# RWKV time mixing multiplied by a top-4 mixture-of-experts, plus residual

A Trainium2 kernel in raw Bass, and a series of changes to it. Each change is traced through the code, then its result is given.

The kernel normalises 2048 token rows, projects them for the RWKV recurrence and routes each row to four of sixteen experts; raw semaphores order all engines. Routed rows are packed into units of 256. For each unit GpSimd gathers rows, Tensor transposes and multiplies, Scalar applies Silu and empties PSUM, Vector's `hidden` forms the gated product, and GpSimd scatters results to `y_rows`. Units 0 to `FIRST - 1` always run, further pairs run under `optional`, and the last two have their own tail addressed through `low`. Vector weaves eight `wkv` pieces, four units each, between its `hidden` calls, then sums the four slots, multiplies by the RWKV result and, in `residual`, adds `x`, which Sync has reloaded into the storage of `kT`.

## The inputs

The reference program's inputs, by name, type and shape:

~~~text
L0_attn_hidden: float32 [4, 512, 256]
L0_attn_time_decay: float32 [256]
L0_attn_time_first: float32 [256]
L0_attn_time_mix_key: float32 [1, 1, 256]
L0_attn_time_mix_value: float32 [1, 1, 256]
L0_attn_time_mix_receptance: float32 [1, 1, 256]
L0_attn_Wk: float32 [256, 256]
L0_attn_Wv: float32 [256, 256]
L0_attn_Wr: float32 [256, 256]
L0_attn_Wo: float32 [256, 256]
L0_ffn_w_router: float32 [16, 256]
L0_ffn_w_gate: float32 [16, 256, 256]
L0_ffn_w_up: float32 [16, 256, 256]
L0_ffn_w_down: float32 [16, 256, 256]
~~~

## The kernel

This version passes the check below. Parts that the changes do not touch are left out, as marked.

~~~python
import concourse.bass as bass
from concourse import mybir
from contextlib import ExitStack
BATCH, SEQ, D = 4, 512, 256
E, TOPK = 16, 4
P = 128
C = D // P
TOK = BATCH * SEQ
T = TOK // P
TB = SEQ // P
ROWS = TOK * TOPK
UNIT = 2 * P
NEED = ROWS // UNIT
FIRST = NEED + 1
BLOCKS = -(-(E - 2) // 2)
NP = FIRST + 2 * BLOCKS
NT = 2 * NP
HALF = NEED // (BATCH * C)
LN_EPS = 1e-5
NEG_INF = -1e38
assert NEED % 2 == 0 and HALF == 4 and C == 2
def rwkv_times_moe(nc, x_in, vec_in, wkT_in, wvT_in, wrT_in, woT_in, wrouT_in, wgu_in, wd_in, out):
    f32, i32 = mybir.dt.float32, mybir.dt.int32
    f16 = mybir.dt.float16
    ALU = mybir.AluOpType
    ACT = mybir.ActivationFunctionType
    X = mybir.AxisListType.X
    xn_rows = nc.dram_tensor("xn_rows", [TOK, D], f32, kind="Internal").ap()
    y_rows = nc.dram_tensor("y_rows", [ROWS, D], f32, kind="Internal").ap()
    x_v = x_in.rearrange("b (t p) d -> p b t d", p=P)
    out_order = lambda a: a.rearrange("b (t p) d -> p (b t) d", p=P)
    out_v = out_order(out)
    xn_v = xn_rows.rearrange("(b t p) d -> p b t d", p=P, t=TB)
    y_v = y_rows.rearrange("(s t p) d -> p t s d", p=P, t=T)
    ctx = ExitStack()
    with ctx:
        def sb(name, shape, dt=f32):
            return ctx.enter_context(nc.sbuf_tensor(name, shape, dt))
        def sem(name):
            return ctx.enter_context(nc.semaphore(name))
        wdn = sb("wdn", [P, C, E, D])
        rows = sb("rows", [P, TOPK * T * D])
        y4 = rows[:, :].rearrange("p (s t n) -> p t s n", t=T, s=TOPK)
        wgu = rows[:, (TOPK - 1) * T * D:(TOPK - 1) * T * D + 2 * C * 2 * D].rearrange("p (b c n) -> p b c n", b=2, c=C)
        kT = sb("kT", [P, C, TOK])
        vT = sb("vT", [P, C, TOK])
        rT = sb("rT", [P, C, TOK])
        woT = sb("woT", [P, C, D])
        ident = sb("ident", [P, P])
        vec = sb("vec", [P, 5 * C])
        decay = sb("decay", [P, C])
        tok_idx = sb("tok_idx", [P, NT], i32)
        dst_idx = sb("dst_idx", [P, NT], i32)
        unit_expert = sb("unit_expert", [1, NP], i32)
        used = sb("used", [1, 6], i32)
        slot_done = sb("slot_done", [1, 2 * (TOPK - 1)], i32)
        coef4 = sb("coef4", [P, T, TOPK])
        XG = 4
        LAG = 6
        e_idx = sb("e_idx", [P, 2 * LAG], i32)
        XNT = C * BATCH * (SEQ + 1)
        MIXN = C * SEQ
        arena = sb("arena", [P, XNT + 6 * MIXN + 3 * C * D])
        at = [0]
        def carve(n):
            at[0] += n
            return arena[:, at[0] - n:at[0]]
# ... lines 68 to 90 left out
        LATE = 7 * D - P // 2
        late = sb("late", [P, LATE])
        lgT = vT[0:E, 1, :].rearrange("e (b s) -> e b s", b=BATCH)
        scr_of, scr_at, scr_end = [rows[:, 0:T * D]], [0], [T * D]
        def scratch(*shape):
            n = 1
            for s in shape:
                n *= s
            v = scr_of[0][:, scr_at[0]:scr_at[0] + n]
            scr_at[0] += n
            assert scr_at[0] <= scr_end[0]
            if len(shape) == 1:
                return v
            names = "abc"[:len(shape)]
            return v.rearrange(f"p ({' '.join(names)}) -> p {' '.join(names)}", **dict(zip(names, shape)))
        stats = scratch(T, 6)
        mv = scratch(T, 2)
        veps, rstd, nbias = (scratch(T) for _ in range(3))
        mhalf = scratch(TB)
        cgt = scratch(T)
        gt, eq, pre, pos, lg = (scratch(T, E) for _ in range(5))
        ntile, base_row, ones16 = (scratch(E) for _ in range(3))
        ntilei = scratch(E).bitcast(i32)
        m8, k8 = (scratch(T, 8) for _ in range(2))
        ntr = scratch(E).bitcast(i32)
        posi, prowi = (scratch(T, TOPK).bitcast(i32) for _ in range(2))
        before, ones = (scratch(P // 2).bitcast(f16) for _ in range(2))
        tdiag, tcol, ended = scratch(E)[0:E], scratch(1)[0:E], scratch(NT // 2).bitcast(f16)[0:E, 0:NP]
        scr_of[0], scr_at[0], scr_end[0] = late, 0, LATE
        prob, slot, keep, z = (scratch(T, E) for _ in range(4))
        sel_flat = scratch(T * E // 2).bitcast(f16)
        sel = sel_flat.rearrange("p (t e) -> p t e", t=T)
        rsum, rinv, wsum, winv = (scratch(T) for _ in range(4))
        ptile, prow = scratch(T * TOPK // 2).bitcast(f16), scratch(T, TOPK)
        val = scratch(2, T)
        iota_row = scratch(P)
        iota16 = scratch(P // 2).bitcast(f16)
        iota_rows16 = scratch(NT // 2).bitcast(f16)
        unmix = scratch(3 * C)
        srow = scratch(TOPK)
        padv = scratch(1)
        padt = scratch(NT)
        endi, endp = scratch(TOPK)[0:1].bitcast(i32), scratch(2, TOPK - 1)[0:1].bitcast(i32)
        tend = scratch(E)
        behind, endf = scratch(TOPK - 1), scratch(TOPK)[0:1]
        dve_slots = lambda t: 2 + t % 2
        RING = 4
        ohA = sb("ohA", [P, RING, TOPK, NT], f16)
        ohB = sb("ohB", [P, RING, TOPK, P], f16)
        late_prod, eqs = (mix[0][w].rearrange("p c (u n) -> p (c u) n", n=TOPK * E) for w in range(2))
        wsel, coef = (mix[0][2][:, 0, n * T * E:(n + 1) * T * E].rearrange("p (t n) -> p t n", t=T) for n in range(2))
        flat_ohA = ohA[:, :, :, :].rearrange("p r s n -> p (r s n)").bitcast(f32)
        signed, token, odd, high = (flat_ohA[:, n * NT:(n + 1) * NT] for n in range(4))
        xre = [kT[:, n % C, (n // C) * SEQ:(n // C + 1) * SEQ].rearrange("p (t n) -> p t n", n=D) for n in range(T // 2)]
        ps = ctx.enter_context(nc.psum_tensor("ps", [P, 8, 512], f32))
        B_XT, B_G, B_HT, B_Y, B_R = 0, 1, 5, 6, 7
        XT_BANK, Y_BANK = [B_XT, B_HT], [B_Y, B_R]
        LAST_Y_BANK = [(Y_BANK[FIRST % 2], B_XT), (Y_BANK[(FIRST - 1) % 2], B_HT)]
        XN_BANK = [(B_XT, B_Y), (B_HT, B_G + 3)]
        S_BANK = [B_G, B_G + 1, B_G + 2, B_G + 3, B_XT, B_HT, B_R, B_Y]
        ADDED, SUMMED, QUARTERS = range(4), range(4, T // 2), 4
        logits = ps[:, B_R, 0:T * E].rearrange("p (t e) -> p t e", t=T)
        LG_BANK = [B_G, B_G + 1, B_G, B_G + 2]
        prefix = ps[:, B_Y, 0:(T + 1) * E].rearrange("p (t e) -> p t e", t=T + 1)
        totals = prefix[:, T, :]
        table = [ps[:, B_HT, 0:NT], ps[:, B_XT, 0:NT]]
        x_in_s = [sem(f"x_in{b}") for b in range(BATCH)]
        route_in, proj_in, wo_in = sem("route_in"), sem("proj_in"), sem("wo_in")
        wgu_loaded, wdn_in = [sem(f"wgu_loaded{i}") for i in range(2)], sem("wdn_in")
        xn_stored = sem("xn_stored")
        consts = sem("consts")
        N_CONSTS = 14
        var_ready, rstd_ready, nbias_ready = sem("var_ready"), sem("rstd_ready"), sem("nbias_ready")
        lg_psum, lg_ready, lg_copied = sem("lg_psum"), sem("lg_ready"), sem("lg_copied")
        unmix_ready, shift_ready = sem("unmix_ready"), sem("shift_ready")
        xn_ready = [sem(f"xn_ready{b}") for b in range(BATCH)]
        xnt_psum, xnt_ready = sem("xnt_psum"), sem("xnt_ready")
        zcol = sem("zcol")
        mix_ready = sem("mix_ready")
        decay_ready = sem("decay_ready")
        proj_psum, proj_out = sem("proj_psum"), sem("proj_out")
        logits_ready, z_ready, ez_ready = sem("logits_ready"), sem("z_ready"), sem("ez_ready")
        sel_ready, count_ready = sem("sel_ready"), sem("count_ready")
        digits_ready = sem("digits_ready")
        ohA_ready, ohB_ready, oh_used = sem("ohA_ready"), sem("ohB_ready"), sem("oh_used")
        slots_known, weights_ready = sem("slots_known"), sem("weights_ready")
        ended_ready, ended_psum, experts_ready = sem("ended_ready"), sem("ended_psum"), sem("experts_ready")
        index_ready, dst_ready = sem("index_ready"), sem("dst_ready")
        pool_turn, ei_ready = sem("pool_turn"), sem("ei_ready")
        xg_in = [sem(f"xg_in{i}") for i in range(XG)]
        y_out = [sem(f"y_out{i}") for i in range(2)]
        xt_psum, xt_ready = sem("xt_psum"), sem("xt_ready")
        gate_psum, up_psum, sg_ready, h_ready = sem("gate_psum"), sem("up_psum"), sem("sg_ready"), sem("h_ready")
        y_psum, y_ready = sem("y_psum"), sem("y_ready")
        last_y_psum, last_y_ready = sem("last_y_psum"), sem("last_y_ready")
        args_ready, exps_ready = sem("args_ready"), sem("exps_ready")
        wkv_ready = sem("wkv_ready")
# ... lines 188 to 195 left out
        def wait(eng, s, value):
            if not isinstance(value, int) or value > 0:
                eng.wait_ge(s, value)
        def units_used(eng):
            return (eng.value_load(used[0:1, 0:1], min_val=NEED // 2, max_val=NP // 2),
                    eng.value_load(used[0:1, 1:2], min_val=FIRST - LAG, max_val=NP - LAG))
        def optional(eng, blocks, body):
            def level(k):
                if k < BLOCKS:
                    with eng.If(blocks > NEED // 2 + k):
                        body(FIRST + 2 * k)
                        body(FIRST + 2 * k + 1)
                        level(k + 1)
            level(0)
        block = ctx.enter_context(nc.Block())
        @block.sync
        def _(sp):
# ... lines 213 to 220 left out
            def reload(b):
                sp.wait_ge(wkv_ready, C * (b + 1))
                for n in range(C * b, C * (b + 1)):
                    sp.dma_start(xre[n], out_order(x_in)[:, 2 * n:2 * n + 2, :]).then_inc(xre_in, 16)
            reload(0)
            halves = lambda a: a.rearrange("b s d -> (b s) d")[0:len(ADDED) * 2 * P]
            sp.dma_start(halves(out), halves(x_in)).then_inc(x_in_out, 16)
            reload(1)
            reload(2)
            counts = [sp.value_load(slot_done[0:1, n:n + 1], min_val=1, max_val=32 * (NP // 2 + 1))
                      for n in range(2 * (TOPK - 1))]
            scattered = [sp.value_load(used[0:1, 3 + par:4 + par], min_val=32 * (NEED // 2), max_val=32 * (NP // 2 + 1))
                         for par in range(2)]
            for s in range(TOPK - 1):
# ... lines 235 to 253 left out
            sp.wait_ge(out_added, 16 * len(ADDED))
        @block.gpsimd
        def _(pool):
            done = [0]
            def link(ins):
                done[0] += 1
                ins.then_inc(pool_step, 1)
                pool.wait_ge(pool_step, done[0])
            link(pool.memset(ident[:, :], 0.0))
            pool.affine_select(out=ident[:, :], in_=ident[:, :], compare_op=ALU.not_equal, fill=1.0,
                               base=0, pattern=[[-1, P]], channel_multiplier=1).then_inc(consts, 1)
            pool.memset(mhalf, -0.5).then_inc(consts, 1)
            link(pool.memset(keep, 1.0))
            pool.memset(keep[:, :, 0:1], 0.0).then_inc(consts, 1)
            pool.memset(ones, 1.0).then_inc(consts, 1)
            pool.memset(ones16, 1.0).then_inc(consts, 1)
            link(pool.memset(before, 1.0))
            pool.affine_select(out=before, in_=before, compare_op=ALU.is_gt, fill=0.0,
                               base=0, pattern=[[1, P]], channel_multiplier=-1).then_inc(consts, 1)
            for dst, pattern, base, chan in ((iota_row, [[1, P]], 0, 0), (iota16, [[1, P]], 0, 0),
                                             (iota_rows16, [[P, NT]], 0, 0),
                                             (srow, [[1, TOPK]], 1, 0), (behind, [[2, TOPK - 1]], -2 * (TOPK - 1), 0), (padv, [[1, 1]], ROWS + 1, 1),
                                             (val[:, 0, :], [[P, T]], 1, 1), (val[:, 1, :], [[-P, T]], -1, -1)):
                pool.iota(dst, pattern, base=base, channel_multiplier=chan,
                          allow_small_or_imprecise_dtypes=True).then_inc(consts, 1)
            pool.wait_ge(consts, N_CONSTS)
            for b in range(BATCH):
                t = slice(b * TB, (b + 1) * TB)
                pool.wait_ge(var_ready, b + 1)
                link(pool.tensor_scalar(veps[:, t], mv[:, t, 1], LN_EPS, None, ALU.add))
                pool.tensor_tensor(rstd[:, t], veps[:, t], mhalf, ALU.pow).then_inc(rstd_ready, 1)
            pool.wait_ge(digits_ready, 1)
            for t in range(T):
                if t >= RING:
                    pool.wait_ge(oh_used, t - RING + 1)
                for s in range(dve_slots(t), TOPK):
                    ins = pool.tensor_scalar(ohB[:, t % RING, s], iota_row, prow[:, t, s:s + 1], val[:, 1 - s % 2, t:t + 1],
                                             ALU.is_equal, ALU.mult)
                ins.then_inc(ohB_ready, 1)
            pool.wait_ge(index_ready, 1)
            pool.wait_ge(xn_stored, 16 * BATCH)
            pool.wait_ge(mix_ready, 2 * 3)
            def wait_alone(s, value):
                wait(pool, s, value)
                if not isinstance(value, int):
                    pool.sem_inc(pool_turn, 1)
            def gather(i):
                wait(pool, xt_psum, i - XG + 1)
                for j in range(2):
                    pool.indirect_dma_start(out=xg[i % XG][:, j, :], out_offset=None, in_=xn_rows,
                                            in_offset=bass.IndirectOffsetOnAxis(ap=tok_idx[:, 2 * i + j:2 * i + j + 1], axis=0)
                                            ).then_inc(xg_in[i % XG], 16)
            def scatter(i, par, idx, n):
                wait_alone(y_ready, i + 1)
                for j in range(2):
                    pool.indirect_dma_start(out=y_rows, in_=ysb[:, par, j, :], in_offset=None,
                                            out_offset=bass.IndirectOffsetOnAxis(ap=idx[:, n + j:n + j + 1], axis=0),
                                            bounds_check=last_row, oob_is_err=False).then_inc(y_out[par], 16)
            last_row = pool.to_reg(ROWS - 1)
            def step(i):
                gather(i)
                if i == LAG:
                    pool.wait_ge(dst_ready, 1)
                if i >= LAG:
                    scatter(i - LAG, (i - LAG) % 2, dst_idx, 2 * (i - LAG))
            for i in range(FIRST):
                if i == 2:
                    pool.wait_ge(mix_ready, BATCH * 3)
                step(i)
            pool.wait_ge(slots_known, 3)
            blocks, low = units_used(pool)
            optional(pool, blocks, step)
            first = pool.value_load(used[0:1, 2:3], min_val=2 * (FIRST - LAG), max_val=2 * (NP - LAG))
            pool.tensor_copy(e_idx[:, :], dst_idx[:, bass.ds(first, 2 * LAG)]).then_inc(ei_ready, 1)
            pool.wait_ge(ei_ready, 1)
            for n in range(LAG - 2):
                scatter(low + n, (FIRST - LAG + n) % 2, e_idx, 2 * n)
            for n in range(2):
                for j in range(2):
                    pool.wait_ge(last_y_ready, 2 * n + j + 1)
                    column = 2 * (LAG - 2 + n) + j
                    pool.indirect_dma_start(out=y_rows, in_=ysb[:, (FIRST + n) % 2, j, :], in_offset=None,
                                            out_offset=bass.IndirectOffsetOnAxis(ap=e_idx[:, column:column + 1], axis=0),
                                            bounds_check=last_row, oob_is_err=False).then_inc(y_out[(FIRST + n) % 2], 16)
            pool.wait_ge(x_in_out, 16)
            for n in ADDED:
# ... lines 340 to 342 left out
        def _(act):
# ... lines 344 to 347 left out
            def load_expert(i):
                wait(act, up_psum, i - 1)
                expert = act.value_load(unit_expert[0:1, i:i + 1], min_val=0, max_val=E - 1)
                act.dma_start(wgu[:, i % 2].rearrange("p c n -> p (c n)"),
                              wgu_in[bass.ds(expert, 1)].rearrange("a p n -> p (a n)")).then_inc(wgu_loaded[i % 2], 16)
            def normalise(b):
                act.wait_ge(nbias_ready, b + 1)
                for t in range(b * TB, (b + 1) * TB):
                    nc.scalar.activation(x_sb[:, t, :], x_sb[:, t, :], ACT.Identity,
                                         bias=nbias[:, t:t + 1], scale=rstd[:, t:t + 1]).then_inc(xn_ready[b], 1)
            def evac_xnt(b):
                for c in range(C):
                    act.wait_ge(xnt_psum, C * b + c + 1)
                    nc.scalar.copy(xnT[:, c, b, 1:SEQ + 1], ps[:, XN_BANK[b % 2][c], :]).then_inc(xnt_ready, 1)
# ... lines 362 to 386 left out
            for b in range(BATCH):
                for w in range(3):
# ... lines 389 to 404 left out
                    if b == 2 and w == 2:
                        act.wait_ge(experts_ready, 1)
                        load_expert(0)
                        load_expert(1)
            def next_expert(i, blocks=None):
                if i < FIRST:
                    load_expert(i)
                else:
                    with act.If(blocks > NEED // 2 + (i - FIRST) // 2):
                        load_expert(i)
            def evac_x(i):
                act.wait_ge(xt_psum, i + 1)
                wait(act, up_psum, i - 1)
                nc.scalar.copy(xTg[:, i % 2].rearrange("p c t -> p (c t)"), ps[:, XT_BANK[i % 2], :]).then_inc(xt_ready, 1)
            def silu(i, par):
                act.wait_ge(gate_psum, i + 1)
                wait(act, h_ready, i - 1)
                nc.scalar.activation(sg[:, par], ps[:, B_G + 2 * par, :], ACT.Silu).then_inc(sg_ready, 1)
            def evac_y(i, par, scattered):
                act.wait_ge(y_psum, i + 1)
                wait(act, y_out[par], scattered)
                nc.scalar.copy(ysb[:, par].rearrange("p j n -> p (j n)"), ps[:, Y_BANK[par], :]).then_inc(y_ready, 1)
            def step(i, blocks=None):
                evac_x(i)
                if i > 0:
                    if i <= NEED and (i - 1) % HALF == 1:
                        piece = (i - 1) // HALF
                        act.wait_ge(args_ready, piece + 1)
                        nc.scalar.activation(args, args, ACT.Exp).then_inc(exps_ready, 1)
                    silu(i - 1, (i - 1) % 2)
                    if i + 1 < NP:
                        next_expert(i + 1, blocks)
                if i > 1:
                    evac_y(i - 2, i % 2, 32 * ((i - 2) // 2))
# ... lines 439 to 445 left out
            for n, (par, column) in enumerate(((FIRST % 2, 5), ((FIRST - 1) % 2, 4))):
                act.wait_ge(y_out[par], act.value_load(used[0:1, column:column + 1], min_val=32 * (NEED // 2 - 1), max_val=32 * (NP // 2)))
                for j in range(2):
                    act.wait_ge(last_y_psum, 2 * n + j + 1)
# ... lines 450 to 455 left out
        def _(pe):
            def product(dst, lhsT, rhs):
                for c in range(C):
                    ins = nc.tensor.matmul(dst, lhsT(c), rhs(c), start=(c == 0), stop=(c == C - 1))
                return ins
            def transpose_xn(b):
                for c in range(C):
                    wait(pe, xnt_ready, C * (b - 2) + c + 1)
                    for t in range(TB):
                        if c == 0:
                            pe.wait_ge(xn_ready[b], t + 1)
                        ins = nc.tensor.transpose(ps[:, XN_BANK[b % 2][c], t * P:(t + 1) * P],
                                                  x_sb[:, b * TB + t, c * P:(c + 1) * P], ident[:, :])
                    ins.then_inc(xnt_psum, 1)
            def route(b):
                pe.wait_ge(xnt_ready, C * (b + 1))
                if b == 2:
                    pe.wait_ge(lg_ready, 1)
                product(ps[0:E, LG_BANK[b], :], lambda c: wrou[:, c, :], lambda c: xnT[:, c, b, 1:SEQ + 1]).then_inc(lg_psum, 1)
            def logits_back(b):
                pe.wait_ge(lg_ready, b + 1)
                if b > 0:
                    pe.wait_ge(lg_copied, b)
                for t in range(TB):
                    ins = nc.tensor.transpose(logits[:, b * TB + t, :], lgT[:, b, t * P:(t + 1) * P], ident[0:E, 0:E])
                ins.then_inc(logits_ready, 1)
            pe.wait_ge(consts, N_CONSTS)
            transpose_xn(0)
            transpose_xn(1)
# ... lines 485 to 494 left out
            pe.wait_ge(proj_in, 16 * 3)
            def project(b, between=lambda n: None):
                for w in range(3):
                    pe.wait_ge(mix_ready, b * 3 + w + 1)
                    for c in range(C):
                        n = (b * 3 + w) * C + c
                        wait(pe, proj_out, n - 3)
                        product(ps[:, B_G + n % 4, :], lambda h: wT[w][:, h, c * P:(c + 1) * P],
                                lambda h: mix[b % 2][w][:, h, :]).then_inc(proj_psum, 1)
                        between(w * C + c)
            def count_rows(b):
                pe.wait_ge(sel_ready, b + 1)
                for t in range(b * TB, (b + 1) * TB):
                    later = T - t
                    nc.tensor.matmul(prefix[:, t + 1:, :], ones, sel[:, t, :].unsqueeze(1).to_broadcast([P, later, E]),
                                     start=(t == 0), stop=False)
                    ins = nc.tensor.matmul(prefix[:, t, :], before, sel[:, t, :], start=False, stop=(t == T - 1))
                if b == BATCH - 1:
                    ins.then_inc(count_ready, 1)
            def between0(n):
                if n == 0:
                    logits_back(BATCH - 1)
                    count_rows(0)
                    count_rows(1)
                if n == 1:
                    count_rows(2)
                if n == 2:
                    count_rows(3)
            def count_ended():
                pe.wait_ge(ended_ready, 1)
                nc.tensor.matmul(ps[0:1, B_R, 0:NP], ones[0:E, 0:1], ended, start=True, stop=True).then_inc(ended_psum, 1)
# ... lines 526 to 541 left out
            def transpose_x(i):
                pe.wait_ge(xg_in[i % XG], 32 * (i // XG + 1))
                wait(pe, xt_ready, i - 1)
                for c in range(C):
                    for j in range(2):
                        ins = nc.tensor.transpose(ps[:, XT_BANK[i % 2], (c * 2 + j) * P:(c * 2 + j + 1) * P],
                                                  xg[i % XG][:, j, c * P:(c + 1) * P], ident[:, :])
                ins.then_inc(xt_psum, 1)
            def gate_up(i, par, loads):
                pe.wait_ge(xt_ready, i + 1)
                pe.wait_ge(wgu_loaded[par], loads)
                for half, free, done in ((0, sg_ready, gate_psum), (1, h_ready, up_psum)):
                    wait(pe, free, i - 1)
                    for h in range(C):
                        at_n = half * D + h * P
                        ins = product(ps[:, B_G + 2 * par + half, h * UNIT:(h + 1) * UNIT],
                                      lambda c: wgu[:, par, c, at_n:at_n + P],
                                      lambda c: xTg[:, par, c, :])
                    ins.then_inc(done, 1)
            def down_tile(bank, j, par, expert):
                return product(ps[:, bank, j * D:(j + 1) * D], lambda h: hT[:, par, h, j * P:(j + 1) * P],
                               lambda h: wdn[:, h, bass.ds(expert, 1), :].rearrange("p a n -> p (a n)"))
            def down(i, par, expert):
                pe.wait_ge(h_ready, i + 1)
                wait(pe, y_ready, i - 1)
                down_tile(Y_BANK[par], 0, par, expert)
                down_tile(Y_BANK[par], 1, par, expert).then_inc(y_psum, 1)
            def down_last(n, i, par, expert):
                pe.wait_ge(h_ready, i + 1)
                wait(pe, y_ready, i - 1)
                for j in range(2):
                    down_tile(LAST_Y_BANK[n][j], j, par, expert).then_inc(last_y_psum, 1)
            def expert_of(i):
                return pe.value_load(unit_expert[0:1, bass.ds(i, 1)], min_val=0, max_val=E - 1)
            def step(i):
                transpose_x(i)
                if i > 0:
                    gate_up(i - 1, (i - 1) % 2, 16 * ((i - 1) // 2 + 1))
                if i == 2:
                    pe.wait_ge(wdn_in, 16)
                if i > 1:
                    down(i - 2, i % 2, expert_of(i - 2))
            pe.wait_ge(experts_ready, 1)
            for i in range(FIRST):
                if i == 1:
                    pe.wait_ge(proj_out, BATCH * 3 * C)
                step(i)
            blocks, low = units_used(pe)
            optional(pe, blocks, step)
            gate_up(low + LAG - 1, (FIRST - 1) % 2, 16 * blocks + 16)
            down_last(0, low + LAG - 2, FIRST % 2, expert_of(low + LAG - 2))
            down_last(1, low + LAG - 1, (FIRST - 1) % 2, expert_of(low + LAG - 1))
            pe.wait_ge(wo_in, 16)
            pe.wait_ge(wkv_ready, C * BATCH)
            for n in range(T // 2):
# ... lines 597 to 599 left out
                for j in range(2):
                    t = 2 * n + j
                    ins = product(ps[:, S_BANK[n], j * D:(j + 1) * D], lambda c: rT[:, c, t * P:(t + 1) * P],
                                  lambda c: woT[:, c, :])
                ins.then_inc(s_psum, 1)
        @block.vector
        def _(dve):
            V = nc.vector
            done = [0]
            def link(ins):
                done[0] += 1
                ins.then_inc(dve_step, 1)
                dve.wait_ge(dve_step, done[0])
            def inner(a, n=E):
                return a.unsqueeze(2).to_broadcast([a.shape[0], a.shape[1], n])
# ... lines 615 to 639 left out
            def mixed(b, w):
                dve.wait_ge(shift_ready, b * 3 + w + 1)
                for c in range(C):
                    ins = V.scalar_tensor_tensor(out=mix[b % 2][w][:, c, :], in0=xnT[:, c, b, 1:SEQ + 1],
                                                 scalar=vec[:, (2 + w) * C + c:(2 + w) * C + c + 1],
                                                 in1=mix[b % 2][w][:, c, :], op0=ALU.mult, op1=ALU.add)
                ins.then_inc(mix_ready, 1)
            flat = lambda a: a.rearrange("p a b -> p (a b)")
            def evac_logits(b):
                dve.wait_ge(lg_psum, b + 1)
                V.tensor_copy(lgT[:, b, :], ps[0:E, LG_BANK[b], :]).then_inc(lg_ready, 1)
            def choose(b):
# ... lines 652 to 666 left out
                V.tensor_tensor(sel[:, tt], gt[:, tt], eq[:, tt], ALU.add).then_inc(sel_ready, 1)
            dve.wait_ge(consts, N_CONSTS)
            dve.wait_ge(decay_ready, 1)
            V.tensor_scalar(decay[:, :], decay[:, :], -1.0, None, ALU.mult)
            evac_logits(0)
            mixed(0, 0)
# ... lines 673 to 683 left out
            dve.wait_ge(count_ready, 1)
            link(V.tensor_scalar(ntilei, totals, float(UNIT - 1), None, ALU.add))
            link(V.tensor_scalar(ntr, ntilei, UNIT - 1, None, ALU.bitwise_and))
            link(V.tensor_tensor(ntile, ntilei, ntr, ALU.subtract))
            link(V.tensor_tensor_scan(tend, ones16, ntile, 0.0, ALU.mult, ALU.add))
            link(V.scalar_tensor_tensor(out=base_row, in0=tend, scalar=1.0, in1=ntile, op0=ALU.add, op1=ALU.subtract))
            link(V.tensor_tensor(pos, prefix[:, 0:T, :], base_row.unsqueeze(1).to_broadcast([P, T, E]), ALU.add))
            link(V.tensor_tensor(pos, pos, sel, ALU.mult))
            for t in range(T):
                ins = V.max(k8[:, t, :], pos[:, t, :])
            link(ins)
            link(V.tensor_scalar(posi, k8[:, :, 0:TOPK], -1.0, None, ALU.add))
            link(V.tensor_scalar(prowi, posi, P - 1, None, ALU.bitwise_and))
            V.tensor_copy(prow, prowi)
            V.tensor_tensor(ptile.rearrange("p (t s) -> p t s", t=T), posi, prowi, ALU.subtract).then_inc(digits_ready, 1)
            eq4 = eqs.rearrange("p t (s e) -> p t s e", s=TOPK)
            by_slot = lambda a: a.unsqueeze(2).to_broadcast([P, T, TOPK, E])
            def row_weights():
                dve.wait_ge(ez_ready, 1)
                dve.wait_ge(proj_psum, (BATCH - 1) * 3 * C)
                V.tensor_reduce(rsum, prob, X, ALU.add)
                link(V.tensor_tensor_scan(flat(slot), flat(keep), flat(sel), 0.0, ALU.mult, ALU.add))
                V.tensor_tensor(slot, slot, sel, ALU.mult)
                link(V.reciprocal(rinv, rsum))
                V.tensor_tensor(eq4, by_slot(slot), srow.unsqueeze(1).unsqueeze(3).to_broadcast([P, T, TOPK, E]), ALU.is_equal)
                link(V.tensor_tensor(prob, prob, inner(rinv), ALU.mult))
                link(V.tensor_tensor(wsel, prob, sel, ALU.mult))
                link(V.tensor_reduce(wsum, wsel, X, ALU.add))
                link(V.reciprocal(winv, wsum))
                link(V.tensor_tensor(coef, wsel, inner(winv), ALU.mult))
                late4 = late_prod.rearrange("p t (s e) -> p t s e", s=TOPK)
                link(V.tensor_tensor(late4, eq4, by_slot(coef), ALU.mult))
                V.tensor_reduce(coef4[:, :, :], late4, X, ALU.add).then_inc(weights_ready, 1)
            def ended_before():
                link(V.tensor_tensor(tdiag, tend[0:E, :], ident[0:E, 0:E], ALU.mult))
                link(V.tensor_reduce(tcol, tdiag, X, ALU.add))
                V.tensor_scalar(ended, iota_row[0:E, 0:NP], float(UNIT), tcol, ALU.mult, ALU.is_ge).then_inc(ended_ready, 1)
            def slots_done():
                link(V.tensor_scalar(endf, tend[0:1, E - TOPK:E], 1.0 / P, None, ALU.mult))
                link(V.scalar_tensor_tensor(out=endf[:, 0:TOPK - 1], in0=behind[0:1, :], scalar=endf[:, TOPK - 1:TOPK],
                                            in1=endf[:, 0:TOPK - 1], op0=ALU.add, op1=ALU.min))
                link(V.tensor_copy(endi, endf))
                link(V.tensor_scalar(used[:, 0:1], endi[:, TOPK - 1:TOPK], 2, None, ALU.logical_shift_right))
                V.tensor_scalar(used[:, 3:4], used[:, 0:1], 32, 32, ALU.mult, ALU.add)
                V.tensor_scalar(used[:, 4:5], used[:, 0:1], 32, None, ALU.mult)
                V.tensor_scalar(used[:, 5:6], used[:, 0:1], 32, -32, ALU.mult, ALU.add)
                link(V.tensor_scalar(used[:, 1:2], used[:, 0:1], 2, 1 - LAG, ALU.mult, ALU.add))
                V.tensor_scalar(used[:, 2:3], used[:, 1:2], 2, None, ALU.mult).then_inc(slots_known, 1)
                for par, more in ((0, 2), (1, 0)):
                    link(V.tensor_scalar(endp[:, par, :], endi[:, 0:TOPK - 1], more, None, ALU.add))
                    link(V.tensor_scalar(endp[:, par, :], endp[:, par, :], 2, None, ALU.logical_shift_right))
                    V.tensor_scalar(slot_done.rearrange("p (s a) -> p a s", a=2)[:, par, :], endp[:, par, :], 5, None,
                                    ALU.logical_shift_left).then_inc(slots_known, 1)
            def expert_of_units():
                dve.wait_ge(ended_psum, 1)
                V.tensor_scalar(unit_expert[:, :], ps[0:1, B_R, 0:NP], float(E - 1), None, ALU.min).then_inc(experts_ready, 1)
            dve.wait_ge(digits_ready, 1)
            MIX_AT = {0: (1, 0), 2: (1, 1), 4: (1, 2), 6: (2, 0), 8: (2, 1), 9: (2, 2), 11: (3, 0), 13: (3, 1)}
            for t in range(T):
                if t in MIX_AT:
                    mixed(*MIX_AT[t])
                if t == 6:
                    ended_before()
# ... lines 747 to 764 left out
            link(V.scalar_tensor_tensor(out=token[:, :], in0=signed[:, :], scalar=-1.0, in1=signed[:, :], op0=ALU.mult, op1=ALU.max))
            link(V.tensor_scalar(dst_idx[:, :], token[:, :], -1.0, None, ALU.add))
            V.tensor_scalar(tok_idx[:, :], dst_idx[:, :], TOK - 1, None, ALU.bitwise_and).then_inc(index_ready, 1)
            mixed(3, 2)
            V.tensor_scalar(padt, signed[:, :], 0.0, padv, ALU.is_equal, ALU.mult)
            link(V.tensor_scalar(odd[:, :], signed[:, :], 0.0, float(TOK), ALU.is_lt, ALU.mult))
            V.scalar_tensor_tensor(out=token[:, :], in0=token[:, :], scalar=-1.0, in1=padt, op0=ALU.add, op1=ALU.add)
# ... lines 772 to 774 left out
            row_weights()
            def hidden(i, par):
                dve.wait_ge(sg_ready, i + 1)
                dve.wait_ge(up_psum, i + 1)
                wait(dve, y_psum, i - 1)
                V.tensor_tensor(hT[:, par].rearrange("p h t -> p (h t)"), sg[:, par], ps[:, B_G + 2 * par + 1, :],
                                ALU.mult).then_inc(h_ready, 1)
            def wkv(o, c, part):
                piece = o * C + c
                cols = slice(o * SEQ, (o + 1) * SEQ)
                k, v, r = kT[:, c, cols], vT[:, c, cols], rT[:, c, cols]
                w, first = decay[:, c:c + 1], vec[:, C + c:C + c + 1]
                m_old, m_new = mrun[:, 0:SEQ], mrun[:, 1:SEQ + 1]
                e_keep, e_new, o_keep, o_new = (args[:, a, :] for a in range(4))
                H = SEQ // 2
                if part == 0:
                    V.memset(mrun[:, 0:1], NEG_INF)
                    V.memset(num[:, 0:1], 0.0)
                    V.memset(den[:, 0:1], 0.0)
                    link(V.tensor_tensor_scan(m_new, w.to_broadcast([P, SEQ]), k, NEG_INF, ALU.add, ALU.max))
                elif part == 1:
                    V.scalar_tensor_tensor(out=e_keep, in0=m_old, scalar=w, in1=m_new, op0=ALU.add, op1=ALU.subtract)
                    V.tensor_tensor(e_new, k, m_new, ALU.subtract)
                    link(V.scalar_tensor_tensor(out=ta, in0=k, scalar=first, in1=m_old, op0=ALU.add, op1=ALU.max))
                elif part == 2:
                    V.tensor_tensor(o_keep, m_old, ta, ALU.subtract)
                    V.scalar_tensor_tensor(out=o_new, in0=k, scalar=first, in1=ta, op0=ALU.add,
                                           op1=ALU.subtract).then_inc(args_ready, 1)
                elif part == 3:
                    dve.wait_ge(exps_ready, piece + 1)
                    link(V.tensor_tensor(tb, e_new, v, ALU.mult))
                    link(V.tensor_tensor_scan(num[:, 1:SEQ + 1], e_keep, tb, 0.0, ALU.mult, ALU.add))
                elif part == 4:
                    V.tensor_tensor_scan(den[:, 1:SEQ + 1], e_keep, e_new, 0.0, ALU.mult, ALU.add)
                    V.tensor_tensor(ta, o_new, v, ALU.mult)
                    link(V.tensor_tensor(tb, o_keep, num[:, 0:SEQ], ALU.mult))
                elif part == 5:
                    V.tensor_tensor(ta, ta, tb, ALU.add)
                    link(V.tensor_tensor(o_keep, o_keep, den[:, 0:SEQ], ALU.mult))
                elif part == 6:
                    link(V.tensor_tensor(o_keep, o_keep, o_new, ALU.add))
                elif part == 7:
                    V.reciprocal(o_keep[:, 0:H], o_keep[:, 0:H])
                elif part == 8:
                    link(V.reciprocal(o_keep[:, H:SEQ], o_keep[:, H:SEQ]))
                elif part == 9:
                    link(V.tensor_tensor(ta, ta, o_keep, ALU.mult))
                    V.tensor_tensor(r, ta, r, ALU.mult).then_inc(wkv_ready, 1)
                    dve.wait_ge(wkv_ready, piece + 1)
            PARTS = (((0,), (1, 2)), ((), (3,)), ((4,), (5, 6)), ((7,), (8, 9)))
            def step(i):
                piece, u = divmod(i, HALF)
                for part in PARTS[u][0] if i < NEED else ():
                    wkv(piece // C, piece % C, part)
                hidden(i, i % 2)
                for part in PARTS[u][1] if i < NEED else ():
                    wkv(piece // C, piece % C, part)
            def weighted(n, k):
                for t in (2 * n, 2 * n + 1):
                    if k == 0:
                        ins = V.tensor_scalar(acc[:, t, :], y4[:, t, 0, :], coef4[:, t, 0:1], None, ALU.mult)
                    else:
                        ins = V.scalar_tensor_tensor(out=acc[:, t, :], in0=y4[:, t, k, :], scalar=coef4[:, t, k:k + 1],
                                                     in1=acc[:, t, :], op0=ALU.mult, op1=ALU.add)
                return ins
            def summed(k, groups):
                for n in groups:
                    ins = weighted(n, k)
                link(ins)
            for i in range(FIRST - 2):
                step(i)
            for part in PARTS[HALF - 1][0] + PARTS[HALF - 1][1]:
                wkv(BATCH - 1, C - 1, part)
            blocks, low = units_used(dve)
            optional(dve, blocks, lambda i: hidden(i - 2, i % 2))
            groups = range(T // 2)
            dve.wait_ge(y_in[0], 16)
            summed(0, groups)
            hidden(low + LAG - 2, FIRST % 2)
            dve.wait_ge(y_in[1], 16)
            summed(1, groups[:6])
            hidden(low + LAG - 1, (FIRST - 1) % 2)
            summed(1, groups[6:])
            for q in range(QUARTERS):
                dve.wait_ge(y_third_in[q], 16)
                summed(2, groups[2 * q:2 * q + 2])
            def gated(n):
                tt = slice(2 * n, 2 * n + 2)
                dve.wait_ge(silu_ready, n + 1)
                dve.wait_ge(s_psum, n + 1)
                V.tensor_tensor(acc[:, tt, :], acc[:, tt, :], ps[:, S_BANK[n], :].rearrange("p (t n) -> p t n", t=2),
                                ALU.mult).then_inc(ffn_times_s, 1)
            def residual(n):
                tt = slice(2 * n, 2 * n + 2)
                dve.wait_ge(ffn_times_s, n + 1)
                V.tensor_tensor(acc[:, tt, :], acc[:, tt, :], xre[n], ALU.add).then_inc(res_ready, 1)
# ... lines 871 to 881 left out
def kernel(**inputs):
# ... lines 883 to 899 left out
    args = [nc.dram_tensor(k, v.shape, mybir.dt.from_np(v.dtype), kind="ExternalInput").ap() for k, v in arrays.items()]
    out = nc.dram_tensor("out", arrays["x_in"].shape, mybir.dt.float32, kind="ExternalOutput").ap()
# ... lines 902 to 905 left out
~~~

## The check

Each version is built for the chip and then run in the instruction-level simulator with its race detector on. The run must end, and the outputs must be finite and agree with the reference within bounds. A version can fail by a data race (a PSUM bank conflict among them), a semaphore race, a deadlock, NaN or inf, wrong values, a read of memory that it has not written, or a refusal by the build. The simulator fills memory that was never written with NaN and refuses most reads of bytes that still belong to an earlier tile.

## Change 1, to the kernel above

~~~diff
--- before.py
+++ after.py
@@ -719,10 +719,7 @@
                 link(V.tensor_reduce(tcol, tdiag, X, ALU.add))
                 V.tensor_scalar(ended, iota_row[0:E, 0:NP], float(UNIT), tcol, ALU.mult, ALU.is_ge).then_inc(ended_ready, 1)
             def slots_done():
-                link(V.tensor_scalar(endf, tend[0:1, E - TOPK:E], 1.0 / P, None, ALU.mult))
-                link(V.scalar_tensor_tensor(out=endf[:, 0:TOPK - 1], in0=behind[0:1, :], scalar=endf[:, TOPK - 1:TOPK],
-                                            in1=endf[:, 0:TOPK - 1], op0=ALU.add, op1=ALU.min))
-                link(V.tensor_copy(endi, endf))
+                link(V.tensor_scalar(endi, tend[0:1, E - TOPK:E], 1.0 / P, None, ALU.mult))
                 link(V.tensor_scalar(used[:, 0:1], endi[:, TOPK - 1:TOPK], 2, None, ALU.logical_shift_right))
                 V.tensor_scalar(used[:, 3:4], used[:, 0:1], 32, 32, ALU.mult, ALU.add)
                 V.tensor_scalar(used[:, 4:5], used[:, 0:1], 32, None, ALU.mult)
~~~

In slots_done, one tensor_scalar now writes endi directly from tend, replacing the path through endf that took a minimum against behind plus the last entry. Two things are to be checked: whether endi receives exact tile counts from the scaled fp32 tend, and whether the slot_done counts that gate y_in[0] and y_in[1] can be reached before vector issues the last two hidden calls.

`ntile` is `ntilei` minus its low eight bits, a multiple of 256, and the scan sums these into `tend`, at most 47 * 256 = 12032. The factor `1.0 / P` is 2^-7, so each product is an even integer of at most 94, exact in fp32, and the conversion to the int32 view `endi` has nothing to round. `link` makes Vector wait for this write before the instruction that fills `used[:, 0:1]` reads it.

Slots are numbered by rising expert, so slot `s` never lies beyond expert 12 + `s`, and the ends of experts 12, 13 and 14 cover slots 0, 1 and 2. If expert 15 ends at unit U, the engines run X = 2 * (U // 2) + 1 units, at least U. Vector has called `hidden` for X - 2 units before it waits on `y_in[0]`, and for X - 1 before `y_in[1]`.

So two units must follow expert 12 and one must follow expert 13. The 8192 rows over 16 experts average 512, two units each. With rows in experts 13 to 15, expert 12 ends by U - 3 and expert 13 by U - 2. The dropped minimum with U - 3, U - 2, U - 1 then equals `tend`, and both counts are reached.

Verdict: it passes the check.

Result: the version passed the check.

## Change 2, on top of change 1

~~~diff
--- before.py
+++ after.py
@@ -132,7 +132,6 @@
         padt = scratch(NT)
         endi, endp = scratch(TOPK)[0:1].bitcast(i32), scratch(2, TOPK - 1)[0:1].bitcast(i32)
         tend = scratch(E)
-        behind, endf = scratch(TOPK - 1), scratch(TOPK)[0:1]
         dve_slots = lambda t: 2 + t % 2
         RING = 4
         ohA = sb("ohA", [P, RING, TOPK, NT], f16)
@@ -159,7 +158,7 @@
         wgu_loaded, wdn_in = [sem(f"wgu_loaded{i}") for i in range(2)], sem("wdn_in")
         xn_stored = sem("xn_stored")
         consts = sem("consts")
-        N_CONSTS = 14
+        N_CONSTS = 13
         var_ready, rstd_ready, nbias_ready = sem("var_ready"), sem("rstd_ready"), sem("nbias_ready")
         lg_psum, lg_ready, lg_copied = sem("lg_psum"), sem("lg_ready"), sem("lg_copied")
         unmix_ready, shift_ready = sem("unmix_ready"), sem("shift_ready")
@@ -272,7 +271,7 @@
                                base=0, pattern=[[1, P]], channel_multiplier=-1).then_inc(consts, 1)
             for dst, pattern, base, chan in ((iota_row, [[1, P]], 0, 0), (iota16, [[1, P]], 0, 0),
                                              (iota_rows16, [[P, NT]], 0, 0),
-                                             (srow, [[1, TOPK]], 1, 0), (behind, [[2, TOPK - 1]], -2 * (TOPK - 1), 0), (padv, [[1, 1]], ROWS + 1, 1),
+                                             (srow, [[1, TOPK]], 1, 0), (padv, [[1, 1]], ROWS + 1, 1),
                                              (val[:, 0, :], [[P, T]], 1, 1), (val[:, 1, :], [[-P, T]], -1, -1)):
                 pool.iota(dst, pattern, base=base, channel_multiplier=chan,
                           allow_small_or_imprecise_dtypes=True).then_inc(consts, 1)
~~~

The scratch views behind and endf and the iota that fills behind are removed, and N_CONSTS goes from 14 to 13. Two things are to be checked: whether the remaining gpsimd instructions that increment consts number exactly N_CONSTS, and whether no instruction still reads or writes behind or endf.

Before the `iota` loop six instructions increment `consts`: the `affine_select` into `ident`, the memsets of `mhalf`, `keep[:, :, 0:1]`, `ones` and `ones16`, and the `affine_select` into `before`. The three memsets inside `link` increment `pool_step` instead. The tuple of the loop now has seven entries: `iota_row`, `iota16`, `iota_rows16`, `srow`, `padv`, `val[:, 0, :]` and `val[:, 1, :]`. Six and seven are 13, and the printed waits on GpSimd, Tensor and Vector all name `N_CONSTS`. Each wait is therefore reached, and only when every constant has been written.

In the version it starts from, `slots_done` writes `endi` straight from `tend`, so neither `behind` nor `endf` stands in a vector instruction. The only other user was the removed loop entry; any remaining use would name an undefined variable while the kernel is built. The two views were the last `scratch` calls on `late`, seven columns together. No earlier view moves, and `scr_at` stays further below `LATE`. The program builds and orders its constants fully.

Verdict: it passes the check.

Result: the version passed the check.

## Change 3, on top of change 1

~~~diff
--- before.py
+++ after.py
@@ -826,6 +826,11 @@
                 hidden(i, i % 2)
                 for part in PARTS[u][1] if i < NEED else ():
                     wkv(piece // C, piece % C, part)
+            for i in range(FIRST - 1):
+                step(i)
+            blocks, low = units_used(dve)
+            optional(dve, blocks, lambda i: step(i - 1))
+            hidden(low + LAG - 1, (FIRST - 1) % 2)
             def weighted(n, k):
                 for t in (2 * n, 2 * n + 1):
                     if k == 0:
~~~

A loop of step calls, an optional section and one hidden call are inserted on the vector engine ahead of weighted, with the later unit code kept. Two things are to be checked: whether each unit's hidden runs once, so that h_ready and hT match what tensor waits for, and whether each wkv piece runs once, so that args, rT and wkv_ready hold the intended values.

With X units in all, `low + LAG` equals X. The inserted `range(FIRST - 1)` calls `hidden` for units 0 to 31, `optional` adds 32 to X - 2, and the single call adds X - 1. The retained code then calls `hidden` for all X units again, which would take `h_ready` towards 2X and rewrite `hT`. That is a fault, but the retained `step(0)` runs a `wkv` part before its `hidden(0)`, so another one is met first.

The inserted steps 0 to 31 run every part of all eight pieces and raise `wkv_ready` to 8. On Sync, `reload(0)` waits only for `wkv_ready` at 2, then DMAs `x` into `xre[0]` and `xre[1]`, which are `kT[:, 0, 0:SEQ]` and `kT[:, 1, 0:SEQ]`.

The retained `step(0)` starts with part 0 of piece 0. After three memsets its `tensor_tensor_scan` reads `k`, again `kT[:, 0, 0:SEQ]`. On the way Vector has waited on `sg_ready`, `up_psum`, `y_psum`, `exps_ready` and its own counts, never on `xre_in`. The DMA's write and the scan's read of `kT` are unordered: a data race, and on a chip the scan could take `x` for `k`.

Verdict: it fails with a data race.

Result: the version failed with a data race.

~~~text
RaceCondition: Single-core race (core 0)
READ(kT) without proper synchronization with prior op WRITE(kT) that updates xre_in to 16, but this READ only waited on xre_in >= 0. The prior op is SDMA packets on HWDGE queue of SP (qSPDynamicHW) engines 0,1,2,3,4,5,6,7,8,9,10,11,12,13,14,15 (#10 on engine 0).
Prior Instruction I-68 :  SP DMACopy wait:S[wkv_ready]>=2 out=[dt.float32@kT_set:[[4096, 128], [256, 2], [1, 256]]] in=[dt.float32@x_in_set:[[256, 128], [32768, 2], [1, 256]]] queue=qSPDynamicHW mode=Copy oob_is_err=True cce_op=AluOpType.bypass single_packet=False ant_dge_precooked=True  update:S[xre_in]+=16
[cut]
~~~

## Change 4, to the kernel above

~~~diff
--- before.py
+++ after.py
@@ -159,10 +159,11 @@
         wgu_loaded, wdn_in = [sem(f"wgu_loaded{i}") for i in range(2)], sem("wdn_in")
         xn_stored = sem("xn_stored")
         consts = sem("consts")
-        N_CONSTS = 14
+        N_CONSTS = 13
         var_ready, rstd_ready, nbias_ready = sem("var_ready"), sem("rstd_ready"), sem("nbias_ready")
         lg_psum, lg_ready, lg_copied = sem("lg_psum"), sem("lg_ready"), sem("lg_copied")
         unmix_ready, shift_ready = sem("unmix_ready"), sem("shift_ready")
+        scaled_ready, half_ready, back_ready = sem("scaled_ready"), sem("half_ready"), sem("back_ready")
         xn_ready = [sem(f"xn_ready{b}") for b in range(BATCH)]
         xnt_psum, xnt_ready = sem("xnt_psum"), sem("xnt_ready")
         zcol = sem("zcol")
~~~

N_CONSTS is lowered from 14 to 13 and three semaphores, scaled_ready, half_ready and back_ready, are declared, while the instructions that increment consts stay as printed. Two things are to be checked: whether the three added semaphores fit the core's semaphore budget, and whether every reader of a gpsimd-written constant, val[:, 1, :] included, is ordered after its write when consts is awaited at 13.

The printed lines declare 68 semaphores and use some 15 more by name, such as `xre_in` and `y_third_in`. Three more stay far below the 256 of a NeuronCore, and nothing waits on them or increments them.

GpSimd still issues fourteen increments of `consts`; the last belongs to the `iota` into `val[:, 1, :]`. The Trainium skill's GPSIMD Engine Reference says that each core goes on to the next instruction after its share of the one before, and that an instruction completes when all eight cores are done. Completions thus follow program order, and a count of 13 leaves only `val[:, 1, :]` open. `ident`, `ones`, `before`, `iota_row`, `srow` and `padv` all lie among the first thirteen.

GpSimd's `ohB` loop reads `val[:, 1, :]` for `s` = 2. Four `link` calls on `veps` precede it, each waiting for an instruction issued after that `iota`. A Vector product of `val` with `prow` needs row positions, hence logits of rows that `normalise` scaled by `rstd`, which GpSimd also writes after the `iota`. Every reader is ordered.

Verdict: it passes the check.

Result: the version passed the check.

## Change 5, to the kernel above

~~~diff
--- before.py
+++ after.py
@@ -11,11 +11,17 @@
 ROWS = TOK * TOPK
 UNIT = 2 * P
 NEED = ROWS // UNIT
-FIRST = NEED + 1
+FIRST = NEED
+PAIRS = E // 2
 BLOCKS = -(-(E - 2) // 2)
 NP = FIRST + 2 * BLOCKS
 NT = 2 * NP
 HALF = NEED // (BATCH * C)
+KEY = 1 << 14
+EXPS_AT = [1, 5, 9, 13, 16, 20, 24, 28]
+WKV_SHORT = [13, 28]
+WKV_PARTS = ((((0,), (1, 2)), ((), (3,)), ((4,), (5, 6)), ((7,), (8, 9))),
+             (((0,), (1, 2)), ((), (3, 4)), ((5, 6), (7, 8, 9))))
 LN_EPS = 1e-5
 NEG_INF = -1e38
 assert NEED % 2 == 0 and HALF == 4 and C == 2
@@ -41,7 +47,7 @@
         wdn = sb("wdn", [P, C, E, D])
         rows = sb("rows", [P, TOPK * T * D])
         y4 = rows[:, :].rearrange("p (s t n) -> p t s n", t=T, s=TOPK)
-        wgu = rows[:, (TOPK - 1) * T * D:(TOPK - 1) * T * D + 2 * C * 2 * D].rearrange("p (b c n) -> p b c n", b=2, c=C)
+        wgu = rows[:, (TOPK - 1) * T * D:].rearrange("p (b c n) -> p b c n", b=4, c=C)
         kT = sb("kT", [P, C, TOK])
         vT = sb("vT", [P, C, TOK])
         rT = sb("rT", [P, C, TOK])
~~~

FIRST becomes NEED, several constants are added, and wgu is viewed as four buffers over the last slot of rows. Two things are to be checked: whether the units covered by each engine's step calls agree with low, the parities and the counts the tail takes from used, and whether range(FIRST - 2) plus the trailing PARTS runs every part of every wkv piece.

`slots_done` still sets `low + LAG` to 2 * `used[0]` + 1, while the engines now run 32 + 2 * (`used[0]` - 16) = 2 * `used[0]` units. The tail's `gate_up(low + LAG - 1, ...)` asks for one `xt_ready` more than the transposes produce, so Tensor would stall there. Vector's `wkv` work needs nothing from that tail and meets its own fault first. The four-buffer `wgu` is harmless: `i % 2` picks the first two buffers at their old offsets.

`range(FIRST - 2)` is now 0 to 29. Step 29 is piece 7 with `u` = 1 and ends with part 3; the trailing `PARTS[HALF - 1]` gives parts 7, 8 and 9. Parts 4, 5 and 6 of piece 7 never run.

In part 2, `o_keep` is `m_old - ta`, and column 0 of `m_old` is `NEG_INF`, so Scalar's `Exp` leaves 0 there. Parts 5 and 6 would have multiplied by `den` and added `o_new`. Without them `V.reciprocal` in part 7 takes 1/0 in column 0 of all 128 partitions. Part 9 then reads `o_keep`, 128 infinities among its 128 * 512 elements.

Verdict: it produces NaN or inf.

Result: the version produced NaN or inf.

~~~text
NonfiniteError: arena has 128 nonfinite elements, 0.1953125%
~~~
